# A change to a kernel

A Trainium2 kernel in Tile for eight cores. Each change is traced through the code before it is run; then its result is given, and at the end why.

## The inputs

From the reference program:

~~~python
kernel_name = 'mk_xattn_seq_d2_seqx_r4_65af5c'
~~~

The reference program's inputs, by name, type and shape, before any split over the cores:

~~~text
x: bfloat16 [4, 1024, 256]
ctx_1024: bfloat16 [4, 154, 256]
L0_xattn_Wq1: bfloat16 [256, 256]
L0_xattn_Wkv1: bfloat16 [256, 512]
L0_xattn_Wo1: bfloat16 [256, 256]
L0_xattn_bo1: bfloat16 [256]
L0_xattn_Wq2: bfloat16 [256, 256]
L0_xattn_Wkv2: bfloat16 [256, 512]
L0_xattn_Wo2: bfloat16 [256, 256]
L0_xattn_bo2: bfloat16 [256]
L0_xattn_Wff1: bfloat16 [256, 2048]
L0_xattn_bff1: bfloat16 [2048]
L0_xattn_Wff2: bfloat16 [1024, 256]
L0_xattn_bff2: bfloat16 [256]
L0_xattn_ln1_s: bfloat16 [256]
L0_xattn_ln1_b: bfloat16 [256]
L0_xattn_ln2_s: bfloat16 [256]
L0_xattn_ln2_b: bfloat16 [256]
L0_xattn_ln3_s: bfloat16 [256]
L0_xattn_ln3_b: bfloat16 [256]
L1_xattn_Wq: bfloat16 [256, 256]
L1_xattn_bq: bfloat16 [256]
L1_xattn_Wk: bfloat16 [256, 256]
L1_xattn_bk: bfloat16 [256]
L1_xattn_Wv: bfloat16 [256, 256]
L1_xattn_bv: bfloat16 [256]
~~~

## The kernel

This version passes the check below.

~~~python
from collections import deque
from concourse import mybir, bass
F32 = mybir.dt.float32
BF = mybir.dt.bfloat16
I32 = mybir.dt.int32
U32 = mybir.dt.uint32
AF = mybir.ActivationFunctionType
ALU = mybir.AluOpType
AX = mybir.AxisListType
ET = mybir.EngineType
EPS = 1e-5
NK = 154
LIMIT = 60.0
def input_shard_spec():
    return {
        "x": (("core_a", "core_b"), None, None),
        "ctx_1024": (("core_a", "core_b"), None, None),
    }
class Item:
    def __init__(self, scores, act, after, pe=0.26, cost=0.905, after_pe=None, after_dve=0.0, needs=None, keys=()):
        self.keys = keys
        self.needs = needs
        self.scores, self.act, self.after = scores, act, after
        self.pe, self.cost, self.after_pe, self.after_dve = pe, cost, after_pe, after_dve
        self.stream = None
class Flow:
    SEM, SWITCH = 0.1, 0.11
    def __init__(self):
        self.pe = self.act = self.dve = 0.0
        self.streams, self.extra = [], deque()
        self.slots = deque([0.0, 0.0], maxlen=2)
        self.banks = deque([0.0, 0.0], maxlen=2)
        self.mode = None
        self.made, self.fresh, self.at = set(), [], {}
        self.pool = 0.0
        self.immediate = self.last = False
    def add(self, gen, rank=1, delay=0.0):
        s = [gen, self.pe + delay, rank]
        self.streams.append(s)
        return s
    def use_pe(self, dt, after, mode):
        start = max(self.pe, after) + (self.SWITCH if mode != self.mode else 0.0)
        self.mode = mode
        self.pe = start + dt
        return self.pe + self.SEM
    def step(self, s):
        try:
            y = next(s[0])
        except StopIteration:
            self.streams.remove(s)
            return
        if isinstance(y, list):
            self.extra.extend(y)
            y[-1].stream = s
            s[1] = float("inf")
            return
        pe, act, dve, lat = y
        t = s[1]
        if pe:
            t = self.use_pe(pe, max(t, self.banks[0]), "m")
        if act:
            self.act = max(self.act, t) + act
            t = self.act + self.SEM
        if dve:
            self.dve = max(self.dve, t) + dve
            t = self.dve + self.SEM
        if pe:
            self.banks.append(t)
        for key in self.fresh:
            self.at[key] = t
        self.fresh.clear()
        s[1] = t + lat if lat or s[2] else self.pe
    def make(self, key):
        self.made.add(key)
        self.fresh.append(key)
    def use_pool(self, dt, after):
        self.pool = max(self.pool, after) + dt
        return self.pool - after + self.SEM
    def need(self, stream, *what):
        while not self.made.issuperset(what):
            self.step(stream)
    def issue(self, it):
        it.scores()
        t = self.use_pe(it.pe, self.slots[0], "s")
        it.act()
        self.act = max(self.act, t) + it.cost
        end = self.act + self.SEM
        if it.after_pe is None:
            it.after()
            if it.after_dve:
                self.dve = max(self.dve, end) + it.after_dve
                end = self.dve + self.SEM
            self.slots.append(end)
        else:
            self.slots.append(end)
            self.pending.append((end, it))
        if it.stream is not None:
            it.stream[1] = end
    def run(self, items=()):
        items, self.pending = deque(items), deque()
        while items or self.extra or self.pending or self.streams:
            if not items and not self.pending and not self.last:
                self.last = True
                self.tail()
            now = self.pe + 0.02
            choice = []
            if items or self.extra:
                q = self.extra if self.extra else items
                known = self.made.issuperset(q[0].keys)
                t = max([self.slots[0]] + [self.at.get(k, 0.0) for k in q[0].keys])
                if known or not self.streams:
                    choice.append((t, 0, lambda: self.issue(q.popleft())))
            if self.pending:
                end, it = self.pending[0]
                if it.needs in self.made or not self.streams or len(self.pending) > 5:
                    choice.append((max(end, self.at.get(it.needs, 0.0)), 1, self.finish))
            for s in self.streams:
                if s[1] < float("inf"):
                    choice.append((s[1], 2 + s[2], lambda s=s: self.step(s)))
            ready = [c for c in choice if c[0] <= now]
            if ready:
                min(ready, key=lambda c: (c[1], c[0]))[2]()
                continue
            t = min(c[0] for c in choice)
            self.pe = max(self.pe, t)
    def finish(self):
        end, it = self.pending.popleft()
        if it.after():
            t = self.use_pe(it.after_pe, end, "v")
            if it.after_dve:
                self.dve = max(self.dve, t) + it.after_dve
    def request(self, *its):
        if self.immediate:
            for it in its:
                it.scores()
                it.act()
                it.after()
        else:
            yield list(its)
def kernel(tc, ins, outs):
    nc = tc.nc
    pid = nc.sync.partition_id()
    half = pid % 2
    W = lambda n: ins["L0_xattn_" + n]
    L = lambda n: ins["L1_xattn_" + n]
    flow = Flow()
    lead = []
    with (
        tc.sbuf_pool(name="const", bufs=1) as cp,
        tc.sbuf_pool(name="work", bufs=1) as wk,
        tc.sbuf_pool(name="pbuf", bufs=10) as pp,
        tc.psum_pool(name="spool", bufs=2) as sp,
        tc.psum_pool(name="upool", bufs=2) as up,
        tc.psum_pool(name="mpool", bufs=2) as mp,
    ):
        mm = nc.tensor.matmul
        tp = nc.tensor.transpose
        wide = [False]
        turn = [0]
        def ps(dt=F32):
            n = 512 if dt == F32 else 1024
            if wide[0]:
                turn[0] += 1
                if turn[0] % 2:
                    return up.tile([128, n], dt, name="mu", tag="u")
            return mp.tile([128, n], dt, name="m", tag="m")
        xv = ins["x"][0]
        x_all = cp.tile([128, 8, 256], BF, name="x_all")
        own = xv[bass.ds(half * 512, 512), :].rearrange("(p t) f -> p t f", p=128)
        oth = xv[bass.ds((1 - half) * 512, 512), :].rearrange("(p t) f -> p t f", p=128)
        for i in range(2):
            nc.sync.dma_start(out=x_all[:, 2 * i : 2 * i + 2, :], in_=own[:, 2 * i : 2 * i + 2, :])
        nc.sync.dma_start(out=x_all[:, 4:8, :], in_=oth)
        def colvec(name, ap, eng):
            t = cp.tile([128, 2], BF, name=name)
            eng.dma_start(out=t[:], in_=ap.rearrange("(k p) -> p k", p=128))
            return t
        def wload(name, ap, kt, n, eng):
            t = cp.tile([128, kt, n], BF, name=name)
            eng.dma_start(out=t[:], in_=ap.rearrange("(k p) n -> p k n", p=128))
            return t
        def bcast(name, ap):
            t = cp.tile([128, 256], BF, name=name)
            nc.sync.dma_start(out=t[:], in_=ap.rearrange("(o n) -> o n", o=1).broadcast_to([128, 256]))
            return t
        wkv1 = wload("wkv1", W("Wkv1"), 2, 512, nc.scalar)
        wq1 = wload("wq1", W("Wq1"), 2, 256, nc.scalar)
        s1 = colvec("s1", W("ln1_s"), nc.scalar)
        b1 = colvec("b1", W("ln1_b"), nc.scalar)
        ctx = cp.tile([128, 2, 256], BF, name="ctx")
        nc.sync.dma_start(out=ctx[:, 0, :], in_=ins["ctx_1024"][0][0:128, :])
        nc.vector.memset(ctx[:, 1, :].bitcast(U32), 0)
        nc.sync.dma_start(out=ctx[0:26, 1, :], in_=ins["ctx_1024"][0][128:154, :])
        wkv2 = wload("wkv2", W("Wkv2"), 2, 512, nc.sync)
        wq2 = wload("wq2", W("Wq2"), 2, 256, nc.sync)
        wkL = wload("wkL", L("Wk"), 2, 256, nc.sync)
        wqL = cp.tile([128, 2, 257], BF, name="wqL")
        nc.sync.dma_start(out=wqL[:, :, 0:256], in_=L("Wq").rearrange("(k p) n -> p k n", p=128))
        nc.sync.dma_start(out=wqL[:, :, 256], in_=L("bq").rearrange("(k p) -> p k", p=128))
        wvL = wload("wvL", L("Wv"), 2, 256, nc.sync)
        bv = bcast("bv", L("bv"))
        bo1 = bcast("bo1", W("bo1"))
        ident = cp.tile([128, 128], BF, name="ident")
        ones = cp.tile([128, 256], BF, name="ones")
        epsc = cp.tile([128, 1], F32, name="epsc")
        mhalf = cp.tile([128, 2], F32, name="mhalf")
        va = [cp.tile([128, 2, 16, 32], BF, name=f"va{i}") for i in range(4)]
        wk1p = cp.tile([128, 2, 16, 32], BF, name="wk1p")
        wq1p = cp.tile([128, 2, 16, 32], BF, name="wq1p")
        wk2p = cp.tile([128, 2, 16, 32], BF, name="wk2p")
        wq2p = cp.tile([128, 2, 16, 32], BF, name="wq2p")
        wo1 = cp.tile([128, 4, 256], BF, name="wo1")
        wo2 = cp.tile([128, 4, 256], BF, name="wo2")
        bff1 = cp.tile([128, 2048], BF, name="bff1")
        def pad(dst, w, eng):
            eng.tensor_copy(dst[:, :, :, 0:16], w.rearrange("p k (h i) -> p k h i", i=16))
        zT = [cp.tile([128, 2, 256], BF, name=f"zT{i}") for i in range(4)]
        z1 = {}
        mv1 = cp.tile([128, 8, 2], F32, name="mv1")
        kq0 = [cp.tile([128, 2, 256], BF, name=f"kq0{g}") for g in range(4)]
        kTt = [[cp.tile([128, 2, 256], BF, name=f"kT{i}{gg}") for gg in range(2)] for i in range(1, 4)]
        q1t = [cp.tile([128, 2, 256], BF, name=f"q1{gg}") for gg in range(2)]
        qp = [cp.tile([128, 2, 4, 256], BF, name=f"qp{c}") for c in range(2)]
        def pad_q(c, gs):
            for j in range(4):
                r = slice(32 * j, 32 * j + 32)
                if c == 0:
                    for g in gs:
                        nc.vector.tensor_copy(qp[c][r, j % 2, g, :], kq0[g][r, 1, :])
                else:
                    nc.vector.tensor_copy(qp[c][r, j % 2, gs[0] : gs[-1] + 1, :], q1t[gs[0] // 2][r, :, :])
        def kT(i, g):
            return kq0[g][:, 0, :] if i == 0 else kTt[i - 1][g // 2][:, g % 2, :]
        def qT(c, g):
            return kq0[g][:, 1, :] if c == 0 else q1t[g // 2][:, g % 2, :]
        def ln1_stats(i):
            for t in range(2 * i, 2 * i + 2):
                st = wk.tile([128, 6], F32, name="st", tag="st", bufs=4)
                nc.vector.bn_stats(st[:], x_all[:, t, :])
                nc.vector.bn_aggr(mv1[:, t, :], st[:])
        def rstd_pow(var, n, tag):
            rs = wk.tile([128, n], F32, name="rs" + tag, tag="rs" + tag, bufs=2)
            ve = wk.tile([128, n], F32, name="ve" + tag, tag="ve" + tag, bufs=2)
            nc.vector.tensor_scalar(ve[:], var, EPS, None, op0=ALU.add)
            nc.gpsimd.tensor_tensor(rs[:], ve[:], mhalf[:, 0:n], op=ALU.pow)
            return rs
        def ln1_apply(i, eng, rs):
            z1[i] = wk.tile([128, 2, 256], BF, name="z1", tag="z1", bufs=2)
            for j in range(2):
                t = 2 * i + j
                eng.tensor_scalar(z1[i][:, j, :], x_all[:, t, :], mv1[:, t, 0:1], rs[:, j : j + 1], op0=ALU.subtract, op1=ALU.mult)
        def ln1_transpose(i, act=False):
            pt = ps(BF)[:, 0:512].rearrange("p (k n) -> p k n", k=2)
            for j in range(2):
                for k in range(2):
                    tp(pt[:, k, j * 128 : (j + 1) * 128], z1[i][:, j, k * 128 : (k + 1) * 128], ident[:])
            for k in range(2):
                if act and k:
                    nc.scalar.activation(zT[i][:, k, :], pt[:, k, :], AF.Identity, scale=s1f[:, k : k + 1], bias=b1f[:, k : k + 1])
                else:
                    nc.vector.tensor_scalar(zT[i][:, k, :], pt[:, k, :], s1[:, k : k + 1], b1[:, k : k + 1], op0=ALU.mult, op1=ALU.add)
        def proj(dst, parts):
            pk = ps().rearrange("p (a n) -> p a n", a=2)
            for a, (w, g, i) in enumerate(parts):
                for k in range(2):
                    mm(pk[:, a, :], lhsT=w[:, k, 4 * g : 4 * g + 4, :], rhs=zT[i][:, k, :], start=k == 0, stop=k == 1)
            return pk
        def proj_kq0(g):
            pk = proj(None, [(wk1p, g, 0), (wq1p, g, 0)])
            nc.scalar.copy(kq0[g][:, 0, :], pk[:, 0, :])
            nc.vector.tensor_copy(kq0[g][:, 1, :], pk[:, 1, :])
            flow.act += 0.26
            pad_q(0, [g])
            flow.make(("k", 0, g // 2, g))
        def proj_k(i, gg):
            pk = proj(None, [(wk1p, 2 * gg, i), (wk1p, 2 * gg + 1, i)])
            nc.vector.tensor_copy(kTt[i - 1][gg][:], pk)
            flow.make(("k", i, gg))
        def proj_q1(gg):
            pk = proj(None, [(wq1p, 2 * gg, 1), (wq1p, 2 * gg + 1, 1)])
            nc.vector.tensor_copy(q1t[gg][:], pk)
            pad_q(1, [2 * gg, 2 * gg + 1])
            flow.make(("q1", gg))
        def proj_v(i):
            pv = ps().rearrange("p (j n) -> p j n", j=2)
            for j in range(2):
                for k in range(2):
                    mm(pv[:, j, :], lhsT=zT[i][:, k, j * 128 : (j + 1) * 128], rhs=wkv1[:, k, 256:512], start=k == 0, stop=k == 1)
            nc.vector.tensor_copy(va[i][:, :, :, 0:16], pv.rearrange("p j (h d) -> p j h d", d=16))
            flow.make(("v", i))
        todo = []
        def attn1_items(n, kp_major, ub, done, shift=None):
            c, qs = n // 2, slice(n % 2 * 128, n % 2 * 128 + 128)
            order = [(g, kp) for kp in range(4) for g in range(4)] if kp_major else [(g, kp) for g in range(4) for kp in range(4)]
            utile, left = {}, {g: 4 for g in range(4)}
            span = 4 if kp_major else 2
            def values(g, kp, pt):
                flow.need(lead[0], ("v", kp))
                b, a = divmod(g, span)
                if b not in utile:
                    utile[b] = up.tile([128, 512], F32, name="u", tag="u")
                u = utile[b][:, 128 * a : 128 * a + 128]
                for kk in range(2):
                    for j in range(4):
                        mm(
                            u[32 * j : 32 * j + 32, :],
                            lhsT=va[kp][:, kk, 4 * g + j, :],
                            rhs=pt[:, j // 2, j % 2, kk, :],
                            start=left[g] == 4 and kk == 0 and a == 0,
                            stop=left[g] == 1 and kk == 1,
                            skip_group_check=True,
                        )
                left[g] -= 1
                if g % span == span - 1 and left[g] == 0:
                    gs = list(range(g + 1 - span, g + 1))
                    nc.vector.tensor_copy(ub[:, gs[0] : g + 1, :], utile[b][:, 0 : 128 * span].rearrange("p (a n) -> p a n", a=span))
                    done(gs)
            def make(g, kp):
                box = {}
                keys = [("k", 0, g // 2, g) if kp == 0 else ("k", kp, g // 2)]
                if c == 1:
                    keys.append(("q1", g // 2))
                def scores():
                    flow.need(lead[0], *keys)
                    st = sp.tile([128, 2, 2, 2, 128], F32, name="s", tag="s")
                    box["s"] = st
                    for kk in range(2):
                        for j in (0, 2, 1, 3):
                            r = slice(64 * (j // 2), 64 * (j // 2) + 64)
                            o = st[:, j // 2, j % 2, kk, :]
                            mm(o, lhsT=kT(kp, g)[r, kk * 128 : (kk + 1) * 128], rhs=qp[c][r, j % 2, g, qs], start=True, stop=shift is None)
                            if shift is not None:
                                mm(o, lhsT=shift[0][:, 4 * g + j, :], rhs=shift[1][:], start=False, stop=True)
                def act():
                    p = pp.tile([128, 2, 2, 2, 128], BF, name="p", tag="p")
                    nc.scalar.activation(p[:], box["s"][:], AF.Exp, scale=0.125)
                    box["p"] = p
                def after():
                    todo.append(lambda: values(g, kp, box["p"]))
                    if len(todo) < 4:
                        return False
                    for v in todo:
                        v()
                    todo.clear()
                    return True
                return Item(scores, act, after, after_pe=0.53, after_dve=0.35 if kp == 3 and g % span == span - 1 else 0.0, needs=("v", kp), keys=keys)
            return [make(g, kp) for g, kp in order]
        cT = cp.tile([128, 2, 160], BF, name="cT")
        cTr = cp.tile([128, 2, 4, 32], BF, name="cTr")
        k2T = cp.tile([128, 4, 160], BF, name="k2T")
        k2r = cp.tile([128, 16, 32], BF, name="k2r")
        k2a = cp.tile([128, 2, 4, 128], BF, name="k2a")
        v2a = cp.tile([128, 16, 32], BF, name="v2a")
        v2r = cp.tile([128, 4, 128], BF, name="v2r")
        tailmask = cp.tile([128, 32], BF, name="tailmask")
        mrow = cp.tile([128, 4, 32], BF, name="mrow")
        m1T = cp.tile([128, 2, 257], BF, name="m1T")
        aL = cp.tile([128, 2, 160], BF, name="aL")
        c0 = cp.tile([128, 160], BF, name="c0")
        vL = cp.tile([128, 2, 256], BF, name="vL")
        wvLT = cp.tile([128, 2, 256], BF, name="wvLT")
        xb1 = cp.tile([128, 4, 256], F32, name="xb1")
        spread = cp.tile([16, 512], BF, name="spread")
        selh = cp.tile([128, 32], BF, name="selh")
        p3s = [cp.tile([128, 160], BF, name=f"p3{t}") for t in range(4)]
        box = {}
        def idle(n):
            d = ps()
            for _ in range(n):
                mm(d[:, 0:256], lhsT=ones[:, 0:128], rhs=ones[:], start=True, stop=True)
        def tail():
            wide[0] = True
            for s in flow.streams:
                s[2] = 2.3 - s[2] if 1 <= s[2] < 1.5 else 1.15
            flow.banks = deque([0.0] * 4, maxlen=4)
        flow.idle, flow.tail = idle, tail
        def pool_fills():
            g = nc.gpsimd
            g.memset(wk2p[:, :, :, 16:32], 0.0)
            pad(wk2p, wkv2[:, :, 0:256], g)
            g.memset(qp[1][:].bitcast(U32), 0)
            g.memset(k2r[:].bitcast(U32), 0)
            g.memset(k2a[:].bitcast(U32), 0)
            g.memset(v2a[:, :, 16:32], 1.0)
            g.memset(v2r[:], 0.0)
            g.memset(mrow[:], 0.0)
            g.memset(mrow[0:1, :, 0:26], 1.0)
            g.memset(c0[:], 0.0)
        def pool_late():
            g = nc.gpsimd
            for t in range(4):
                g.tensor_tensor(xb1[:, t, :], x_all[:, t, :], bo1[:], op=ALU.add)
            g.memset(spread[:], 1.0)
            g.affine_select(out=spread[:], in_=spread[:], pattern=[[1, 512]], compare_op=ALU.is_ge, fill=0.0, base=0, channel_multiplier=-32)
            g.affine_select(out=spread[:], in_=spread[:], pattern=[[-1, 512]], compare_op=ALU.is_ge, fill=0.0, base=31, channel_multiplier=32)
            g.memset(wq2p[:, :, :, 16:32], 0.0)
            pad(wq2p, wq2[:], g)
            g.memset(selh[:], 1.0)
            g.affine_select(out=selh[:], in_=selh[:], pattern=[[-32, 32]], compare_op=ALU.is_ge, fill=0.0, base=0, channel_multiplier=1)
            g.affine_select(out=selh[:], in_=selh[:], pattern=[[32, 32]], compare_op=ALU.is_ge, fill=0.0, base=31, channel_multiplier=-1)
            for v in ("s2", "b2", "s3", "b3"):
                f = cp.tile([128, 2], F32, name=v + "f")
                g.tensor_copy(f[:], box[v][:])
                box[v] = f
            for t in range(4):
                g.memset(p3s[t][:, NK:160], 0.0)
        def late_loads():
            for t, ap in ((wo1, W("Wo1")), (wo2, W("Wo2"))):
                nc.gpsimd.memset(t[:].bitcast(U32), 0)
                v = ap.rearrange("(g j i) n -> j i g n", j=4, i=16)
                for j in range(4):
                    nc.sync.dma_start(out=t[32 * j : 32 * j + 16, :, :], in_=v[j])
                if t is wo1:
                    box["s2"], box["b2"] = colvec("s2", W("ln2_s"), nc.sync), colvec("b2", W("ln2_b"), nc.sync)
            box["s3"], box["b3"] = colvec("s3", W("ln3_s"), nc.sync), colvec("b3", W("ln3_b"), nc.sync)
            box["bo2"] = bcast("bo2", W("bo2"))
            box["bff2"] = bcast("bff2", W("bff2"))
            box["wff1"] = wload("wff1", W("Wff1"), 2, 2048, nc.sync)
            box["wff2"] = wload("wff2", W("Wff2"), 8, 256, nc.sync)
            nc.gpsimd.memset(bff1[:].bitcast(U32), 0)
            nc.sync.dma_start(out=bff1[0:1, :], in_=W("bff1").rearrange("(o n) -> o n", o=1))
        def ctx_side():
            pt = ps(BF)[:, 0:320].rearrange("p (k n) -> p k n", k=2)
            for k in range(2):
                tp(pt[:, k, 0:128], ctx[:, 0, k * 128 : (k + 1) * 128], ident[:])
                tp(pt[:, k, 128:160], ctx[0:32, 1, k * 128 : (k + 1) * 128], ident[0:32, 0:32])
            nc.vector.tensor_copy(cT[:], pt)
            for j in range(4):
                nc.vector.tensor_copy(cTr[:, :, j, :], cT[:, :, 128:160])
            yield 0.3, 0, 0.4, 0
            for gg in range(2):
                pk = ps()[:, 0:320].rearrange("p (a n) -> p a n", a=2)
                for a in range(2):
                    g = 2 * gg + a
                    for k in range(2):
                        mm(pk[:, a, :], lhsT=wk2p[:, k, 4 * g : 4 * g + 4, :], rhs=cT[:, k, :], start=k == 0, stop=k == 1)
                nc.vector.tensor_copy(k2T[:, 2 * gg : 2 * gg + 2, :], pk)
                yield 0.33, 0, 0.4, 0
            for j in range(4):
                r = slice(32 * j, 32 * j + 32)
                nc.gpsimd.tensor_copy(k2r[r, j:16:4, :], k2T[r, :, 128:160])
                nc.gpsimd.tensor_copy(k2a[r, j % 2, :, :], k2T[r, :, 0:128])
            pv = ps()[:, 0:256]
            for k in range(2):
                mm(pv, lhsT=cT[:, k, 0:128], rhs=wkv2[:, k, 256:512], start=k == 0, stop=k == 1)
            nc.vector.tensor_copy(v2a[:, :, 0:16], pv.rearrange("p (h d) -> p h d", d=16))
            yield 0.27, 0, 0.33, 0.6
            pv = ps()
            for k in range(2):
                mm(pv[:, 0:256], lhsT=cTr[:, k, :, :], rhs=wkv2[:, k, 256:512], start=k == 0, stop=k == 1)
            mm(pv[:, 256:288], lhsT=mrow[:], rhs=ones[:, 0:32], start=True, stop=True)
            nc.vector.tensor_copy(tailmask[:], pv[:, 256:288])
            v = pv[:, 0:256].rearrange("p (g h d) -> p g h d", g=4, d=16)
            for j in range(4):
                r = slice(32 * j, 32 * j + 32)
                nc.vector.tensor_copy(v2r[r, :, 32 * j : 32 * j + 16], v[r, :, j, :])
                for g in range(4):
                    nc.gpsimd.tensor_copy(v2r[r, g, 32 * j + 16 : 32 * j + 32], tailmask[r, 0:16])
            yield 0.4, 0, 0.65, 1.0
            flow.made.add("ctx2")
            for f in range(2):
                pm = ps()
                for g in range(2):
                    mm(pm[:, 0:257], lhsT=wkL[:, g, f * 128 : (f + 1) * 128], rhs=wqL[:, g, :], start=g == 0, stop=g == 1)
                nc.vector.tensor_copy(m1T[:, f, :], pm[:, 0:257])
                yield 0.27, 0, 0.33, 0
            pt = ps(BF)[:, 0:512].rearrange("p (k n) -> p k n", k=2)
            for k in range(2):
                for g in range(2):
                    tp(pt[:, k, g * 128 : (g + 1) * 128], wvL[:, g, k * 128 : (k + 1) * 128], ident[:])
            nc.vector.tensor_copy(wvLT[:], pt)
            yield 0.3, 0, 0.33, 0
            pa = ps()
            for f in range(2):
                for k in range(2):
                    mm(pa[:, 160 * f : 160 * f + 160], lhsT=m1T[:, k, f * 128 : (f + 1) * 128], rhs=cT[:, k, :], start=k == 0, stop=k == 1)
            for k in range(2):
                mm(pa[0:1, 320:480], lhsT=m1T[:, k, 256:257], rhs=cT[:, k, :], start=k == 0, stop=k == 1)
            nc.vector.tensor_copy(aL[:], pa[:, 0:320].rearrange("p (f n) -> p f n", f=2))
            nc.vector.tensor_copy(c0[0:1, :], pa[0:1, 320:480])
            yield 0.5, 0, 0.65, 0
            pv = ps().rearrange("p (i n) -> p i n", i=2)
            for i, n in ((0, 128), (1, 32)):
                for k in range(2):
                    mm(pv[0:n, i, :], lhsT=cT[:, k, i * 128 : i * 128 + n], rhs=wvLT[:, k, :], start=k == 0, stop=k == 1)
            for i, n in ((0, 128), (1, 32)):
                nc.vector.tensor_tensor(vL[0:n, i, :], pv[0:n, i, :], bv[0:n, :], op=ALU.add)
            yield 0.55, 0, 0.7, 0
            flow.made.add("ctx")
        mxk = cp.tile([128, 4], F32, name="mxk")
        mxq = cp.tile([128, 2], F32, name="mxq")
        mx2 = cp.tile([128, 8], F32, name="mx2")
        def norm_max(dst, srcs, n):
            sqs = []
            for ap in srcs:
                m = ap.shape[1]
                sq = wk.tile([128, m, n], BF, name="sq", tag=f"sq{m}_{n}", bufs=5 - m if m < 4 else 2)
                sqs += [sq[:, a, :] for a in range(m)]
                for a in range(0, m, 2):
                    r = slice(a, min(m, a + 2))
                    if flow.last and flow.act < flow.dve:
                        nc.scalar.square(sq[:, r, :], ap[:, r, :])
                        yield 0, 0.05 + 0.0009 * n * (r.stop - a), 0, 0
                    else:
                        nc.vector.tensor_tensor(sq[:, r, :], ap[:, r, :], ap[:, r, :], op=ALU.mult)
                        yield 0, 0, 0.0008 * n * (r.stop - a), 0
            if not flow.last:
                yield 0, 0, 0, 1.0
            pm = ps()[:, 0:n]
            for g in range(4):
                mm(pm[32 * g : 32 * g + 32, :], lhsT=selh[:], rhs=sqs[g], start=True, stop=True)
            nc.vector.tensor_reduce(dst, pm, axis=AX.X, op=ALU.max)
            yield 0.25, 0, 0.3, 0
        def until(what):
            while what not in flow.made:
                yield 0, 0, 0, 0.5
        def guard1():
            yield from until("ctx2")
            for i in range(4):
                srcs = [kq0[g][:, 0:1, :] for g in range(4)] if i == 0 else [kTt[i - 1][gg][:] for gg in range(2)]
                yield from norm_max(mxk[:, i : i + 1], srcs, 256)
            yield from norm_max(mxq[:, 0:1], [kq0[g][:, 1:2, :] for g in range(4)], 256)
            yield from norm_max(mxq[:, 1:2], [q1t[gg][:] for gg in range(2)], 256)
            yield from norm_max(mx2[:, 0:1], [k2T[:]], 160)
        flag = cp.tile([1, 2], I32, name="flag")
        bounds = [0]
        def counted(gen):
            yield from gen
            bounds[0] += 1
            if bounds[0] == 5:
                yield from verdict()
        def verdict():
            t = wk.tile([128, 8], F32, name="vd", tag="vd")
            nc.vector.tensor_reduce(t[:, 0:1], mxk[:], axis=AX.X, op=ALU.max)
            nc.vector.tensor_reduce(t[:, 1:2], mxq[:], axis=AX.X, op=ALU.max)
            nc.vector.tensor_reduce(t[:, 2:3], mx2[:, 1:5], axis=AX.X, op=ALU.max)
            nc.vector.tensor_tensor(t[:, 3:4], t[:, 0:1], t[:, 1:2], op=ALU.mult)
            nc.vector.tensor_tensor(t[:, 4:5], mx2[:, 0:1], t[:, 2:3], op=ALU.mult)
            ok = wk.tile([128, 2], BF, name="vok", tag="vok")
            nc.vector.tensor_scalar(ok[:], t[:, 3:5], (8.0 * LIMIT) ** 2, None, op0=ALU.is_le)
            pm = ps()
            mm(pm[0:1, 0:2], lhsT=ones[:, 0:1], rhs=ok[:], start=True, stop=True)
            nok = wk.tile([1, 2], F32, name="nok", tag="nok")
            nc.vector.tensor_copy(nok[:], pm[0:1, 0:2])
            nc.vector.tensor_scalar(flag[:, 0:1], nok[:, 0:1], nok[:, 1:2], None, op0=ALU.add)
            yield 0.1, 0, 0.2, 0
        def evac(dst, src, dt, scale=None, bias=None):
            if flow.last and flow.act + dt < flow.dve + dt:
                if scale is None:
                    nc.scalar.copy(dst, src)
                else:
                    nc.scalar.activation(dst, src, AF.Identity, scale=scale, bias=bias)
                return dt, 0
            if scale is None:
                nc.vector.tensor_copy(dst, src)
            else:
                nc.vector.tensor_scalar(dst, src, scale, bias, op0=ALU.mult, op1=ALU.add)
            return 0, dt
        o_all = cp.tile([128, 4, 256], BF, name="o_all")
        every = cp.tile([128, 8, 4, 256], BF, name="every")
        def normalize(us, aT, n):
            G, T = us.shape[1], n // 128
            sm = ps()
            for t in range(T):
                for g in range(G):
                    c = 4 * (t * G + g)
                    mm(sm[:, c : c + 4], lhsT=us[:, g, t * 128 : (t + 1) * 128], rhs=ident[:, 16:128:32], start=True, stop=True)
            rc = wk.tile([128, T, 4 * G], BF, name="rc", tag=f"rc{G}{T}", bufs=3)
            with nc.allow_low_precision(reason="softmax normalizer in bf16"):
                nc.vector.reciprocal(rc[:], sm[:, 0 : 4 * T * G].rearrange("p (t h) -> p t h", t=T))
            yield 0.08, 0, 0.17, 0
            pr = ps(BF)
            for t in range(T):
                tp(pr[0 : 4 * G, t * 128 : (t + 1) * 128], rc[:, t, :], ident[:])
            rT = wk.tile([4 * G, n], BF, name="rT", tag=f"rT{G}{n}", bufs=3)
            a, d = evac(rT[:], pr[0 : 4 * G, 0:n], 0.2)
            yield 0.1, a, d, 0
            rb = ps()
            for g in range(G):
                mm(rb[:, g * n : (g + 1) * n], lhsT=spread[0 : 4 * G, g * 128 : (g + 1) * 128], rhs=rT[:], start=True, stop=True)
            nc.vector.tensor_tensor(aT, us, rb[:, 0 : G * n].rearrange("p (g n) -> p g n", g=G), op=ALU.mult)
            yield 0.07 * G, 0, 0.15 * G, 0
        def layer_norm_T(xr, s, b, zzT, sfx):
            mv = wk.tile([128, 2], F32, name="mv", tag="mv" + sfx, bufs=2)
            st = wk.tile([128, 6], F32, name="st", tag="st", bufs=4)
            nc.vector.bn_stats(st[:], xr[:])
            nc.vector.bn_aggr(mv[:], st[:])
            rs = rstd_pow(mv[:, 1:2], 1, "l" + sfx)
            yield 0.53, 0, 0.85, max(0.7, flow.use_pool(0.55, max(flow.pe, flow.dve) + 0.85))
            zz = wk.tile([128, 256], BF, name="zz", tag="zz" + sfx, bufs=2)
            nc.vector.tensor_scalar(zz[:], xr[:], mv[:, 0:1], rs[:], op0=ALU.subtract, op1=ALU.mult)
            yield 0, 0, 0.33, 0
            pt = ps(BF)
            for k in range(2):
                tp(pt[:, k * 128 : (k + 1) * 128], zz[:, k * 128 : (k + 1) * 128], ident[:])
            ad = [evac(zzT[:, k, :], pt[:, k * 128 : (k + 1) * 128], 0.26, s[:, k : k + 1], b[:, k : k + 1]) for k in range(2)]
            yield 0.15, ad[0][0] + ad[1][0], ad[0][1] + ad[1][1], 0
        def out_proj(aT, wo, res, xr):
            po = ps()[:, 0:256]
            for g in range(4):
                mm(po, lhsT=aT[:, g, :], rhs=wo[:, g, :], start=g == 0, stop=g == 3)
            nc.vector.tensor_tensor(xr[:], po, res, op=ALU.add)
        def post(n, aT, sel=None):
            c, t = n // 2, n % 2
            sfx = str(n)
            x1 = wk.tile([128, 256], F32, name="x1", tag="x1" + sfx)
            out_proj(aT[:], wo1, xb1[:, 2 * c + t, :], x1)
            zzT = wk.tile([128, 2, 128], BF, name="zzT", tag="zzT" + sfx, bufs=2)
            yield from layer_norm_T(x1, box["s2"], box["b2"], zzT, sfx)
            nc.gpsimd.tensor_tensor(x1[:], x1[:], box["bo2"][:], op=ALU.add)
            flow.use_pool(0.63, flow.dve)
            q2 = wk.tile([128, 4, 128], BF, name="q2", tag="q2" + sfx)
            pq = ps().rearrange("p (g n) -> p g n", g=4)
            for g in range(4):
                for k in range(2):
                    mm(pq[:, g, :], lhsT=wq2p[:, k, 4 * g : 4 * g + 4, :], rhs=zzT[:, k, :], start=k == 0, stop=k == 1)
            a, d = evac(q2[:], pq, 0.55)
            yield 0.53, a, d, 0
            mT = None
            yield from until("ctx2")
            if sel is None:
                flow.add(counted(norm_max(mx2[:, 1 + n : 2 + n], [q2[:]], 128)), rank=1.15 if flow.last else 3)
            else:
                m2 = wk.tile([128, 16], BF, name="m2", tag="m2")
                for h in range(16):
                    r = slice(32 * (h % 4), 32 * (h % 4) + 32)
                    sx = ps()[:, 0:NK]
                    mm(sx, lhsT=q2[r, h // 4, :], rhs=k2T[r, h // 4, 0:NK], start=True, stop=True)
                    nc.vector.tensor_reduce(m2[:, h : h + 1], sx, axis=AX.X, op=ALU.max, negate=True)
                pt = ps(BF)[0:16, 0:128]
                tp(pt, m2[:], ident[:])
                mT = wk.tile([16, 128], BF, name="mT2", tag="mT2")
                nc.vector.tensor_copy(mT[:], pt)
            last = mT is None
            pr = wk.tile([128, 4, 128], BF, name="pr", tag="pr" + sfx)
            sr = ps().rearrange("p (g n) -> p g n", g=4)
            for g in range(4):
                mm(sr[:, g, :], lhsT=k2r[:, 4 * g : 4 * g + 4, :], rhs=q2[:, g, :], start=True, stop=last)
                if not last:
                    mm(sr[:, g, :], lhsT=spread[:, g * 128 : (g + 1) * 128], rhs=mT[:], start=False, stop=True)
            nc.scalar.activation(pr[:], sr, AF.Exp, scale=0.125)
            yield 0.27, 0.48, 0, 0
            p2 = []
            def make(gg):
                bx = {}
                def scores():
                    s = sp.tile([128, 2, 4, 128], F32, name="s", tag="s")
                    bx["s"] = s
                    for a in range(2):
                        g = 2 * gg + a
                        for j in (0, 2, 1, 3):
                            r = slice(64 * (j // 2), 64 * (j // 2) + 64)
                            mm(s[:, j // 2, 2 * a + j % 2, :], lhsT=k2a[r, j % 2, g, :], rhs=q2[r, g, :], start=True, stop=last)
                            if not last:
                                mm(s[:, j // 2, 2 * a + j % 2, :], lhsT=sel[:, 4 * g + j, :], rhs=mT[:], start=False, stop=True)
                def act():
                    p = pp.tile([128, 2, 4, 128], BF, name="p", tag="p")
                    nc.scalar.activation(p[:], bx["s"][:], AF.Exp, scale=0.125)
                    p2.append(p)
                return Item(scores, act, lambda: None)
            yield from flow.request(make(0), make(1))
            us = wk.tile([128, 4, 128], BF, name="us2", tag="us2" + sfx)
            u = ps().rearrange("p (g n) -> p g n", g=4)
            for g in range(4):
                mm(u[:, g, :], lhsT=v2r[:, g, :], rhs=pr[:, g, :], start=g == 0, stop=True, skip_group_check=True)
            for g in range(4):
                for j in range(4):
                    mm(u[32 * j : 32 * j + 32, g, :], lhsT=v2a[:, 4 * g + j, :], rhs=p2[g // 2][:, j // 2, 2 * (g % 2) + j % 2, :], start=False, stop=True, skip_group_check=True)
            a, d = evac(us[:], u, 0.55)
            yield 0.55, a, d, 0
            yield from normalize(us[:], us[:], 128)
            x2 = wk.tile([128, 256], F32, name="x2", tag="x2" + sfx)
            out_proj(us[:], wo2, x1[:], x2)
            zzT = wk.tile([128, 2, 128], BF, name="zzT", tag="zzT" + sfx, bufs=2)
            yield from layer_norm_T(x2, box["s3"], box["b3"], zzT, sfx)
            nc.gpsimd.tensor_tensor(x2[:], x2[:], box["bff2"][:], op=ALU.add)
            flow.use_pool(0.63, flow.dve)
            hT = wk.tile([128, 8, 128], BF, name="hT", tag="hT" + sfx)
            def make_ff(fp):
                bx = {}
                def scores():
                    pf = sp.tile([128, 2, 4, 128], F32, name="s", tag="s")
                    bx["s"] = pf
                    for w, off in ((0, 1024), (1, 0)):
                        for i in range(2):
                            col = off + (2 * fp + i) * 128
                            mm(pf[:, w, i, :], lhsT=bff1[:, col : col + 128], rhs=ones[:, 0:128], start=True, stop=False)
                            for k in range(2):
                                mm(pf[:, w, i, :], lhsT=box["wff1"][:, k, col : col + 128], rhs=zzT[:, k, :], start=False, stop=k == 1)
                def act():
                    th = wk.tile([128, 2, 128], BF, name="th", tag="th" + sfx, bufs=2)
                    nc.scalar.activation(th[:], bx["s"][:, 0, 0:2, :], AF.Tanh, scale=0.851)
                    bx["th"] = th
                def after():
                    a = wk.tile([128, 2, 128], BF, name="ga", tag="ga" + sfx, bufs=2)
                    nc.vector.scalar_tensor_tensor(a[:], bx["th"][:], 1.0, bx["s"][:, 0, 0:2, :], op0=ALU.add, op1=ALU.mult)
                    nc.vector.tensor_tensor(hT[:, 2 * fp : 2 * fp + 2, :], a[:], bx["s"][:, 1, 0:2, :], op=ALU.mult)
                return Item(scores, act, after, pe=0.8, cost=0.265, after_dve=0.68)
            if flow.last:
                yield from flow.request(*(make_ff(fp) for fp in range(4)))
            else:
                for fp in range(4):
                    yield from flow.request(make_ff(fp))
            x3b = wk.tile([128, 256], BF, name="x3b", tag="x3b" + sfx)
            pf = ps()[:, 0:256]
            for f in range(8):
                mm(pf, lhsT=hT[:, f, :], rhs=box["wff2"][:, f, :], start=f == 0, stop=f == 7)
            nc.vector.scalar_tensor_tensor(x3b[:], pf, 0.5, x2[:], op0=ALU.mult, op1=ALU.add)
            yield 1.05, 0, 0.34, 0
            pt = ps(BF)[:, 0:256]
            for k in range(2):
                tp(pt[:, k * 128 : (k + 1) * 128], x3b[:, k * 128 : (k + 1) * 128], ident[:])
            x3T = wk.tile([128, 256], BF, name="x3T", tag="x3T" + sfx)
            a, d = evac(x3T[:], pt, 0.3)
            yield 0.15, a, d, 0
            yield from until("ctx")
            s = ps()[:, 0:NK]
            mm(s, lhsT=ones[:, 0:128], rhs=c0[:, 0:NK], start=True, stop=False)
            for k in range(2):
                mm(s, lhsT=x3T[:, k * 128 : (k + 1) * 128], rhs=aL[:, k, 0:NK], start=False, stop=k == 1)
            nm = wk.tile([128, 1], F32, name="nm", tag="nm" + sfx)
            nc.vector.tensor_reduce(nm[:], s, axis=AX.X, op=ALU.max, negate=True)
            p3 = p3s[n]
            sm = wk.tile([128, 1], F32, name="sm", tag="sm" + sfx)
            nc.scalar.activation(p3[:, 0:NK], s, AF.Exp, bias=nm[:], accum_out=sm[:])
            ri = wk.tile([128, 1], F32, name="ri", tag="ri" + sfx)
            nc.vector.reciprocal(ri[:], sm[:])
            yield 0.25, 0.4, 0.35, 0.2
            pt2 = ps(BF)
            tp(pt2[:, 0:128], p3[:, 0:128], ident[:])
            tp(pt2[0:32, 128:256], p3[:, 128:160], ident[:])
            p3T = wk.tile([128, 256], BF, name="p3T", tag="p3T" + sfx)
            evac(p3T[:, 0:128], pt2[:, 0:128], 0.15)
            a, d = evac(p3T[0:32, 128:256], pt2[0:32, 128:256], 0.15)
            yield 0.15, 2 * a, 2 * d, 0
            pf2 = ps()[:, 0:256]
            mm(pf2, lhsT=p3T[:, 0:128], rhs=vL[:, 0, :], start=True, stop=False)
            mm(pf2, lhsT=p3T[0:32, 128:256], rhs=vL[0:32, 1, :], start=False, stop=True)
            nc.vector.scalar_tensor_tensor(o_all[:, 2 * c + t, :], pf2, ri[:], x3b[:], op0=ALU.mult, op1=ALU.add)
            yield 0.27, 0, 0.34, 0
        ub = [cp.tile([128, 4, 128], BF, name=f"ub{n}") for n in range(4)]
        aT = [cp.tile([128, 4, 128], BF, name=f"aT{n}") for n in range(4)]
        s1f = cp.tile([128, 2], F32, name="s1f")
        b1f = cp.tile([128, 2], F32, name="b1f")
        def finish_groups(n):
            count = [0]
            def after(gs):
                us, dst = ub[n][:, gs[0] : gs[-1] + 1, :], aT[n][:, gs[0] : gs[-1] + 1, :]
                def run():
                    yield 0, 0, 0, 0.9
                    yield from until("late")
                    yield from normalize(us, dst, 128)
                    count[0] += len(gs)
                    if count[0] == 4:
                        flow.add(post(n, aT[n]), rank=1.3 - 0.1 * n if flow.last else 1 + 0.1 * n)
                flow.add(run(), rank=1)
            return after
        rs = {}
        def stats(i):
            ln1_stats(i)
            rs[i] = rstd_pow(mv1[:, 2 * i : 2 * i + 2, 1], 2, f"p{i}")
        def first():
            proj_kq0(2)
            yield 0.53, 0, 1.0, 0
            ln1_transpose(1)
            yield 0.3, 0, 0.75, 0
            proj_kq0(3)
            yield 0.53, 0, 1.0, 0
            proj_v(0)
            yield 0.53, 0, 0.6, 0
            proj_k(1, 0)
            yield 0.53, 0, 0.6, 0
            proj_k(1, 1)
            yield 0.53, 0, 0.6, 0
            ln1_apply(2, nc.vector, rs[2])
            yield 0, 0, 0.55, 0
            proj_v(1)
            yield 0.53, 0, 0.6, 0.05
            ln1_transpose(2)
            yield 0.3, 0, 0.75, 0.05
            proj_k(2, 0)
            yield 0.53, 0, 0.6, 0
            stats(3)
            pool_fills()
            late_loads()
            pool_late()
            flow.made.add("late")
            yield 0, 0, 1.2, 0
            proj_k(2, 1)
            yield 0.53, 0, 0.6, 0
            ln1_apply(3, nc.vector, rs[3])
            yield 0, 0, 0.55, 0
            proj_v(2)
            yield 0.53, 0, 0.6, 0.05
            ln1_transpose(3)
            yield 0.3, 0, 0.75, 0.05
            proj_k(3, 0)
            yield 0.53, 0, 0.6, 0
            proj_k(3, 1)
            yield 0.53, 0, 0.6, 0
            proj_v(3)
            yield 0.53, 0, 0.6, 0
            for gg in range(2):
                proj_q1(gg)
                yield 0.53, 0, 1.4, 0
            flow.add(ctx_side(), rank=0.5)
        with tc.manual_schedule(engines={ET.PE, ET.Activation, ET.DVE, ET.Pool}):
            nc.vector.memset(ones[:], 1.0)
            nc.vector.memset(epsc[:], EPS)
            nc.vector.memset(mhalf[:], -0.5)
            nc.gpsimd.memset(wq1p[:, :, :, 16:32], 0.0)
            nc.gpsimd.affine_select(out=ident[:], in_=ones[:, 0:128], pattern=[[-1, 128]], compare_op=ALU.is_equal, fill=0.0, base=0, channel_multiplier=1)
            nc.vector.memset(wk1p[:, :, :, 16:32], 0.0)
            nc.gpsimd.memset(qp[0][:].bitcast(U32), 0)
            nc.vector.memset(va[0][:, :, :, 16:32], 1.0)
            pad(wq1p, wq1[:], nc.gpsimd)
            nc.gpsimd.tensor_copy(s1f[:], s1[:])
            nc.gpsimd.tensor_copy(b1f[:], b1[:])
            for i in range(1, 4):
                nc.gpsimd.memset(va[i][:, :, :, 16:32], 1.0)
            wide[0] = True
            warm = ps()
            for _ in range(26):
                mm(warm[:, 0:256], lhsT=ones[:, 0:128], rhs=ones[:], start=True, stop=True)
            ln1_stats(0)
            sd = wk.tile([128, 2], F32, name="sd", tag="sd")
            nc.scalar.activation(sd[:], mv1[:, 0:2, 1], AF.Sqrt, bias=epsc[:])
            dummy = wk.tile([128, 1], F32, name="dummy", tag="dummy")
            nc.scalar.activation(dummy[:], epsc[:], AF.Exp)
            rs0 = wk.tile([128, 2], F32, name="rsq", tag="rsq")
            pad(wk1p, wkv1[:, :, 0:256], nc.vector)
            nc.vector.reciprocal(rs0[:], sd[:])
            ln1_apply(0, nc.vector, rs0)
            ln1_transpose(0, act=True)
            stats(1)
            idle(4)
            pk = proj(None, [(wk1p, 0, 0), (wq1p, 0, 0)])
            idle(10)
            nc.vector.tensor_copy(kq0[0][:, 0, :], pk[:, 0, :])
            nc.scalar.copy(kq0[0][:, 1, :], pk[:, 1, :])
            pad_q(0, [0])
            ln1_apply(1, nc.vector, rs[1])
            stats(2)
            flow.made.add(("k", 0, 0, 0))
            wide[0] = False
            lead.append(flow.add(first(), rank=0))
            items = [it for pair in zip(*(attn1_items(n, True, ub[n], finish_groups(n)) for n in range(2))) for it in pair]
            ahead = items[1].scores
            def second():
                ahead()
                proj_kq0(1)
                flow.pe += 0.5
                flow.dve = max(flow.dve, flow.pe + 0.15) + 1.1
                flow.at[("k", 0, 0, 1)] = flow.dve + 0.15
                flow.fresh.clear()
            items[1].scores = second
            flow.add(counted(guard1()), rank=3, delay=28.0)
            for n in range(2, 4):
                items += attn1_items(n, False, ub[n], finish_groups(n))
            flow.pe = flow.act = 10.0
            flow.dve = 11.4
            flow.run(items)
            assert bounds[0] == 5
        count = nc.values_load(flag[0:1, 0:1], min_val=0, max_val=256)
        with tc.If(count < 256):
            flow.immediate = True
            sel = x_all[0:16, :, :].rearrange("p t f -> p (t f)").rearrange("p (h n) -> p h n", h=16)
            nc.gpsimd.memset(sel, 1.0)
            nc.gpsimd.affine_select(out=sel, in_=sel, pattern=[[-1, 16], [0, 128]], compare_op=ALU.is_equal, fill=0.0, base=0, channel_multiplier=1)
            for n in range(4):
                c, qs = n // 2, slice(n % 2 * 128, n % 2 * 128 + 128)
                m1 = wk.tile([128, 16], BF, name="m1", tag="m1")
                for h in range(16):
                    r = slice(32 * (h % 4), 32 * (h % 4) + 32)
                    s = sp.tile([128, 4, 256], F32, name="s", tag="s")
                    for i in range(4):
                        mm(s[:, i, :], lhsT=qT(c, h // 4)[r, qs], rhs=kT(i, h // 4)[r, :], start=True, stop=True)
                    nc.vector.tensor_reduce(m1[:, h : h + 1], s[:].rearrange("p a n -> p (a n)"), axis=AX.X, op=ALU.max, negate=True)
                pt = ps(BF)[0:16, 0:128]
                tp(pt, m1[:], ident[:])
                mT = wk.tile([16, 128], BF, name="mT", tag="mT")
                nc.vector.tensor_copy(mT[:], pt)
                for it in attn1_items(n, False, ub[n], lambda gs: None, (sel, mT)):
                    it.scores()
                    it.act()
                    it.after()
                for _ in normalize(ub[n][:], aT[n][:], 128):
                    pass
                for _ in post(n, aT[n], sel):
                    pass
        ov = outs[0].rearrange("b s f -> (b s) f").rearrange("(r p t) f -> p r t f", r=8, p=128)
        with tc.collective(replica_groups=[list(range(8))], shared_outs=[every[:]], sems=2) as cc:
            for c, sem in enumerate(cc.sems):
                r = slice(2 * c, 2 * c + 2)
                cc.remote_dma_broadcast_einops(every[:, :, r, :], o_all[:, r, :], remote_sem=sem, repeat="R p t f -> S p R t f")
            for c, sem in enumerate(cc.sems):
                r = slice(2 * c, 2 * c + 2)
                cc.wait_inc(sem, 16, acquire=[every[:, :, r, :]])
                nc.sync.dma_start(out=ov[:, :, r, :].rearrange("p r t f -> p r (t f)"), in_=every[:, :, r, :].rearrange("p r t f -> p r (t f)"))
~~~

## The check

Each version is built for the chip and then run in the instruction-level simulator with its race detector on. The run must end, and the outputs must be finite and agree with the reference within bounds. A version can fail by a data race, a semaphore race, a deadlock, NaN or inf, wrong values, a read of memory that it has not written, or a refusal by the build. The simulator fills memory that was never written with NaN and refuses most reads of bytes that still belong to an earlier tile. Tile gives a tile its slot at its first write; tiles of one tag take their slots in the order in which the code first writes them, while other ready work may be reordered; a deadlock over slots is found when the kernel is built.

## Change 1, to the kernel above

~~~diff
--- before.py
+++ after.py
@@ -371,7 +371,8 @@
         def tail():
             wide[0] = True
             for s in flow.streams:
-                s[2] = 2.3 - s[2] if 1 <= s[2] < 1.5 else 1.15
+                if s[2] >= 1:
+                    s[2] = 2.3 - s[2] if s[2] < 1.5 else 1.15
             flow.banks = deque([0.0] * 4, maxlen=4)
         flow.idle, flow.tail = idle, tail
         def pool_fills():
@@ -515,12 +516,13 @@
             while what not in flow.made:
                 yield 0, 0, 0, 0.5
         def guard1():
-            yield from until("ctx2")
+            yield from until(("q1", 1))
             for i in range(4):
                 srcs = [kq0[g][:, 0:1, :] for g in range(4)] if i == 0 else [kTt[i - 1][gg][:] for gg in range(2)]
                 yield from norm_max(mxk[:, i : i + 1], srcs, 256)
             yield from norm_max(mxq[:, 0:1], [kq0[g][:, 1:2, :] for g in range(4)], 256)
             yield from norm_max(mxq[:, 1:2], [q1t[gg][:] for gg in range(2)], 256)
+            yield from until("ctx2")
             yield from norm_max(mx2[:, 0:1], [k2T[:]], 160)
         flag = cp.tile([1, 2], I32, name="flag")
         bounds = [0]
@@ -753,7 +755,7 @@
                     count[0] += len(gs)
                     if count[0] == 4:
                         flow.add(post(n, aT[n]), rank=1.3 - 0.1 * n if flow.last else 1 + 0.1 * n)
-                flow.add(run(), rank=1)
+                flow.add(run(), rank=0.95)
             return after
         rs = {}
         def stats(i):
~~~

### Trace

1. The diff, hunk by hunk.
 - `tail()` now re-ranks a stream only if `s[2] >= 1`. It touches host-side priorities only.
 - `guard1` waits for `("q1", 1)` first and for `"ctx2"` only before the k2T bound. This moves the reads of kq0, kTt, q1t and selh, the `sq*` tags, the "m" PSUM tag, and the writes of mxk and mxq.
 - `run()` in `finish_groups` is added at rank 0.95 instead of 1. This reorders emission of `normalize` (tags rc, rT, "m").

2. Does the new key ever appear? `proj_q1(gg)` runs `flow.make(("q1", gg))` for gg = 0, 1, so `("q1", 1)` enters `made`. `until` yields `0, 0, 0, 0.5`, so the stream's time advances by 0.5 on each trip and the host loop ends.

3. Are the operands of the earlier bounds written? kq0[0] is written before `run`, kq0[1] in `second()`, and kq0[2] and kq0[3] in `first()`. kTt: `proj_k(1,0)` through `proj_k(3,1)` all precede `proj_q1` in `first()`. q1t[0] is copied before q1t[1], and the key is made after that second copy. Every source is therefore written in program order, and Tile adds the cross-engine waits.

4. selh is the less obvious operand: `mm(pm[32 * g : ...], lhsT=selh[:], ...)`. It is filled by `pool_late()`, which `first()` calls after `stats(3)`, before `proj_k(2, 1)` and long before `proj_q1(1)`. Its first write precedes the first read. Could PE, waiting for selh, close a cycle with Pool? The Pool work before selh consists of fills, the `affine_select`s of ident and spread, the `s1f` and `b1f` copies, the powers in `rstd_pow` for `stats(1)` to `stats(3)`, the `pad`s of loaded weights, and the xb1 adds. These need DMAs and earlier Pool or DVE data, and no guard product. No cycle appears.

5. k2T stays behind `"ctx2"`, which `ctx_side` adds after both k2T copies. `ctx_side` is added after the `proj_q1` loop and does not depend on the guard, so the second `until` ends as well.

6. Slots of the guard. For i = 0, m = 1 gives tag sq1_256 with bufs 5-1 = 4: four tiles, then four matmuls read them. For i = 1, 2, 3, m = 2 gives sq2_256 with 3 slots: two tiles are held, and the next trip's first write follows the previous matmuls in emission. mxq column 0 reuses the four sq1 slots after their readers; column 1 uses sq2. sq4_160 appears once. Only one guard stream uses these, so moving it makes no reversed wait.

7. PSUM: `pm = ps()[:, 0:n]` is allocated, written and reduced with no yield between. The "m" slots are therefore never held across a switch, whatever order the ranks produce. The pm output is [128, 256] fp32, 1 KiB, within a 2 KiB bank. The same holds for sm, pr and rb in `normalize`.

8. Can the rank change crowd a shared tag? rc and rT have 3 slots; rc is held from one step to the next, likewise rT. Runs for n = 0, 1 are one each (span 4, G = 4); for n = 2, 3 there are two each (span 2, G = 2, separate tag). Rank 0.95 makes a run finish before posts, and the first hunk keeps it there in the tail, where formerly 1 became 1.3. This shortens holding times.

9. sq4_128 has 2 slots for four post bounds. Three open at once would make DVE wait on a later PE read. Posts 0 and 1 start near the middle, post 2 after n = 2, and post 3 last. Their rank stays 3 before the tail and 1.15 in it. The guard, also rank 3, now does most of its trips earlier, leaving less competition. Exact emission depends on the host clock and is not reproduced here; a residual deadlock possibility stays, but the change pushes against it.

10. Tail arithmetic: a post at 1, 1.1, 1.2 becomes 1.3, 1.2, 1.1 as before; rank 3 becomes 1.15. Ranks 0, 0.5 and 0.95 stay. Rank 0 in `s[1] = t + lat if lat or s[2] else self.pe` still gets `self.pe`, so it advances.

11. The verdict: `counted` fires once for the guard and once for each post, five in all, so `assert bounds[0] == 5` holds. mxk[0:4], mxq[0:2], mx2[0] and mx2[1:5] are all written by then, and no value formula changed.

12. Weighing: the riskiest new access is the earlier read of selh, closed by `pool_late()` preceding `proj_q1` in `first()`. Only a shift of emission order against small tag rotations remains, and no printed line leads it to a cycle. The forecast is a pass.

Verdict before the run: it passes the check (chance of passing: 85 in 100).

### Result

The version deadlocked.

~~~text
concourse.bass_interp.DeadlockException: Deadlock detected!
Tile sq_2107 (needed by I-2108, InstTensorTensor from kernel.py::506) is waiting for a slot of tag 'sq4_128' of pool 'work' (bufs=2); all of that tag's slots are held by sq_1938, sq_1940.
If the tiles on a line above must be live at the same time, raise bufs= for their tag or give some of them another tag.
Core 0, ins I-2125, InstTensorTensor from kernel.py::583 deadlocked waiting for instruction I-2108, InstTensorTensor from kernel.py::506 to start in instruction I-2125
Core 0, ins I-2148, InstTensorCopy from kernel.py::557 deadlocked waiting for instruction I-2125, InstTensorTensor from kernel.py::583 to start in instruction I-2148
Core 0, ins I-2162, InstMatmult from kernel.py::603 deadlocked waiting for instruction I-2125, InstTensorTensor from kernel.py::583 to complete in instruction I-2162
Core 0, ins I-2163, InstMatmult from kernel.py::603 deadlocked waiting for instruction I-2125, InstTensorTensor from kernel.py::583 to complete in instruction I-2163
Core 0, ins I-2163, InstMatmult from kernel.py::603 deadlocked waiting for instruction I-2162, InstMatmult from kernel.py::603 to start in instruction I-2163
Core 0, ins I-2164, InstMatmult from kernel.py::603 deadlocked waiting for instruction I-2163, InstMatmult from kernel.py::603 to start in instruction I-2164
Core 0, ins I-2166, InstTensorTensor from kernel.py::604 deadlocked waiting fo
~~~

## Trying a fix

Step 9 found it: sq_2107, written by I-2108 (line 506), is the third open `sq4_128` tile; sq_1938 and sq_1940 hold both slots. Four slots give each of the four q2 bounds its own. `rc` and `rT` likewise allow four holders in three; shrinking `sq4_160` and `sq2_256` supplies space.

~~~diff
--- before.py
+++ after.py
@@ -496,5 +496,5 @@
             for ap in srcs:
                 m = ap.shape[1]
-                sq = wk.tile([128, m, n], BF, name="sq", tag=f"sq{m}_{n}", bufs=5 - m if m < 4 else 2)
+                sq = wk.tile([128, m, n], BF, name="sq", tag=f"sq{m}_{n}", bufs=4 // m if m < 4 else 4 if n == 128 else 1)
                 sqs += [sq[:, a, :] for a in range(m)]
                 for a in range(0, m, 2):
@@ -568,5 +568,5 @@
                     c = 4 * (t * G + g)
                     mm(sm[:, c : c + 4], lhsT=us[:, g, t * 128 : (t + 1) * 128], rhs=ident[:, 16:128:32], start=True, stop=True)
-            rc = wk.tile([128, T, 4 * G], BF, name="rc", tag=f"rc{G}{T}", bufs=3)
+            rc = wk.tile([128, T, 4 * G], BF, name="rc", tag=f"rc{G}{T}", bufs=4)
             with nc.allow_low_precision(reason="softmax normalizer in bf16"):
                 nc.vector.reciprocal(rc[:], sm[:, 0 : 4 * T * G].rearrange("p (t h) -> p t h", t=T))
@@ -575,5 +575,5 @@
             for t in range(T):
                 tp(pr[0 : 4 * G, t * 128 : (t + 1) * 128], rc[:, t, :], ident[:])
-            rT = wk.tile([4 * G, n], BF, name="rT", tag=f"rT{G}{n}", bufs=3)
+            rT = wk.tile([4 * G, n], BF, name="rT", tag=f"rT{G}{n}", bufs=4)
             a, d = evac(rT[:], pr[0 : 4 * G, 0:n], 0.2)
             yield 0.1, a, d, 0
~~~

Each of the four posts opens one q2 bound, so four slots end that wait. The guard is one stream: it holds two `sq2_256` tiles and writes `sq4_160` once. Per partition the squares change by 2048 - 1024 - 1280 = -256 bytes and `rc` with `rT` add 576, so 320 bytes more in an SBUF already near 207 KiB. Space, or a hidden wait for the ten `p` slots, remains the risk, and both look small. Chance of passing: 85 in 100.

The patched version passed the check.

The run confirms that the squares, `rc`, `rT` and the cut tags fit and that no other wait shows in this order; the patched version was not run on a chip. The patch cures the fault for the check and keeps all of change 1. It gives up one `sq4_160` and one `sq2_256` slot. The `rc` and `rT` increases were not tested alone, so their need is not proven. The ten `p` slots remain uncounted.

## Why change 1 failed

The rule, from the code: all four compute engines stand under `manual_schedule` and keep the emitted order, so where work queued behind the waiting write can feed the read that frees a slot, a tag held across yields is safe in every host order only with as many slots as tiles of it that the streams can hold together. With fewer, the host order can place a waiting square on DVE ahead of DVE work that feeds PE instructions queued before the releasing matmuls, and then neither engine advances. Before change 1 the tag had the same two slots, protected only by the host order. Which hunk was decisive was not run.

On a chip. The build stops while the instructions are being ordered, so no program exists and nothing reaches a chip.

The trace in hindsight. Step 9 reached the exact place, "sq4_128 has 2 slots for four post bounds", and dismissed it with "the change pushes against it". That was assumed: an earlier guard and runs at 0.95 do not bound how many posts sit between their first square and their matmuls. It left "a residual deadlock possibility" without asking whether DVE work behind the waiting square feeds PE ahead of the read that would free a slot.

The code shows the exposure. Before the tail the bound runs at rank 3, below every post, and yields `0, 0, 0, 1.0` between its squares and its matmuls; posts are served first when ready. In the tail it becomes 1.15, while a post 2 or 3 that is added there enters at 1.1 or 1.0. Nothing limits open bounds to two.

Step 12 then called the earlier selh read the riskiest access, although step 4 had closed it, and step 8's shorter holding concerns rc and rT, not sq. Step 8 also undercounted those tags: it listed only the runs, but each post's `normalize(us[:], us[:], 128)` also has G = 4 and T = 1 and so shares the three-slot rc and rT tags with the runs for n = 0, 1. Its "Rank 0.95 makes a run finish before posts" was too strong: `Flow.run` compares ranks only among the choices whose time has come, so a post can step in while a run waits for its next time. Step 12's "no printed line leads it to a cycle" was false as well, since the two slots of sq4_128 and the yields in `norm_max` are printed. The patched version no longer depends on the ranks for this tag.

To carry over. When a change alters the ranks or start times of generators that fix the emission order under `manual_schedule`, count for each tag held across a yield how many tiles of it the streams can hold at once. If that exceeds `bufs`, and work queued behind the waiting write can feed the read that frees a slot, only the host order stands between the kernel and a slot cycle, so work out that order before calling it safe.
